# A change to a kernel

A Trainium2 kernel in raw Bass for eight cores. Each change is traced through the code before it is run; then its result is given, and at the end why.

## The inputs

The reference program's inputs, by name, type and shape, before any split over the cores:

~~~text
x: float32 [2, 1024, 256]
cond_1024: float32 [2, 256]
L0_cond_W: float32 [512, 512]
L0_cond_W_b: float32 [512]
L0_cond_U: float32 [512, 256]
L0_cond_U_b: float32 [256]
L0_attn_Wq: float32 [1024, 128]
L0_attn_Wk: float32 [256, 128]
L0_attn_Wv: float32 [256, 128]
L0_attn_Wo: float32 [256, 1024]
L0_attn_q_phase_angle: float32 [16]
L0_attn_alibi_log_slopes: float32 [16]
L0_cond2_W1: float32 [256, 256]
L0_cond2_b1: float32 [256]
L0_cond2_W2: float32 [256, 256]
L0_cond2_b2: float32 [256]
L0_ffn_Wg: float32 [8, 256]
L0_ffn_bg: float32 [8]
L0_ffn_W1: float32 [8, 64, 256]
L0_ffn_W2: float32 [8, 256, 64]
~~~

## The kernel

This version passes the check below. Parts that the changes do not touch are left out, as marked.

~~~python
from contextlib import ExitStack
import concourse.bass as bass
import numpy as np
from concourse import mybir
F32 = mybir.dt.float32
F16 = mybir.dt.float16
U32 = mybir.dt.uint32
I32 = mybir.dt.int32
ACT = mybir.ActivationFunctionType
ALU = mybir.AluOpType
AX = mybir.AxisListType
P = 128
B, T, D = 2, 1024, 256
CORES = 8
STRIPES = CORES // B
ROWS = T // STRIPES
KT = D // P
G3 = 3 * D
GT = G3 // P
WSCALE = 64.0
# ... lines 21 to 28 stand in the diff
IC = INNER // P
NB = T // P
KEY_CHUNKS = P // STEPS
QW = P // STRIPES
HALF_T = T // 2
SCORE_SCALE = HD ** -0.5
POS_SCALE = 16.0
# ... lines 36 to 42 left out
EXPERTS, RANK = 8, 64
ER = EXPERTS * RANK
MT = ER // P
QB = ROWS // P
FFN_SCALE = 2.0
# ... lines 48 to 50 left out
def build(nc, ins, out):
    with ExitStack() as ctx:
        def sb(name, shape, dt=F32):
            return ctx.enter_context(nc.sbuf_tensor(name, shape, dt))
        kept = Kept()
        kept.ident = sb("ident", [P, P])
        kept.ident16 = sb("ident16", [P, P], F16)
        kept.big_ident, kept.ident_by_key = sb("big_ident", [P, P], F16), sb("ident_by_key", [P, P], F16)
        kept.hist_hi, kept.hist_lo = (sb(name, [P, KT, NB, STEPS, KEY_CHUNKS], F16) for name in ("hist_hi", "hist_lo"))
        kept.stripe_is = sb("stripe_is", [P, STRIPES])
        kept.x_rows = sb("x_rows", [P, KT, ROWS])
        kept.wq_hi, kept.wq_lo = sb("wq_hi", [P, INNER], F16), sb("wq_lo", [P, INNER], F16)
        kept.wkv_hi, kept.wkv_lo = sb("wkv_hi", [P, 2, GROUPS * HD], F16), sb("wkv_lo", [P, 2, GROUPS * HD], F16)
        kept.woT_hi, kept.woT_lo = sb("woT_hi", [P, IC, D], F16), sb("woT_lo", [P, IC, D], F16)
        kept.w1_hi, kept.w1_lo = sb("w1_hi", [P, KT, ER], F16), sb("w1_lo", [P, KT, ER], F16)
        kept.wg_hi, kept.wg_lo = sb("wg_hi", [P, KT, EXPERTS], F16), sb("wg_lo", [P, KT, EXPERTS], F16)
        kept.w2T_hi, kept.w2T_lo = sb("w2T_hi", [P, MT, D], F16), sb("w2T_lo", [P, MT, D], F16)
        kept.bg_wide = sb("bg_wide", [P, EXPERTS])
        kept.gate = sb("gate", [P, KT])
        kept.spread = sb("spread", [64, ER], F16)
        kept.expert_no = sb("expert_no", [P, EXPERTS])
        kept.mask_q = sb("mask_q", [P, P], F16)
        kept.mask_k = sb("mask_k", [P, QW], F16)
        kept.wo_raw, kept.w1_raw, kept.w2_raw = sb("wo_raw", [P, IC, D]), sb("w1_raw", [P, KT, ER]), sb("w2_raw", [P, MT, D])
        kept.wg_raw = sb("wg_raw", [P, KT, EXPERTS])
        kept.select = sb("select", [P, STRIPES, P], F16)
        kept.q_a = sb("q_a", [P, GROUPS, NB, REP, QW], F16)
        kept.k_a = sb("k_a", [P, GROUPS, T], F16)
        kept.v_hi, kept.v_lo = sb("v_hi", [P, NB, GROUPS, 2 * HD], F16), sb("v_lo", [P, NB, GROUPS, 2 * HD], F16)
# ... lines 80 to 83 left out
def gru_phase(nc, ctx, sems, ins, kept):
    def sb(name, shape, dt=F32):
        return ctx.enter_context(nc.sbuf_tensor(name, shape, dt))
    def sem(name):
        return sems.enter_context(nc.semaphore(name))
    w_hi, w_lo = sb("w_hi", [P, 2 * KT, G3], F16), sb("w_lo", [P, 2 * KT, G3], F16)
    bias = sb("bias", [P, GT])
    scaled_bias = sb("scaled_bias", [P, GT])
# ... lines 92 to 98 stand in the diff
    t32, t_hi, t_lo = sb("t32", wide), sb("t_hi", wide, F16), sb("t_lo", wide, F16)
# ... lines 100 to 127 stand in the diff
    x_in = [sem(f"x_in{c}") for c in range(2)]
    w_in = [[sem(f"w_in{n}_{part}") for part in ("W", "U")] for n in range(2)]
    angle_in, slope_in, small_in, bias_in, h0_in, wq_in, tables_in, stripe_in, rest_in, cond_in, late_in, ident_in, keys_in = (
        sem(name) for name in ("angle_in", "slope_in", "small_in", "bias_in", "h0_in", "wq_in", "tables_in", "stripe_in", "rest_in", "cond_in", "late_in", "ident_in", "keys_in"))
    warm_set, bias_set = sem("warm_set"), sem("bias_set")
    x_hi_set, x_split = [sem(f"x_hi_set{c}") for c in range(2)], sem("x_split")
    w_hi_set, w_split = sem("w_hi_set"), sem("w_split")
    xp_sums, xp_hi_set, xp_split = sem("xp_sums"), sem("xp_hi_set"), sem("xp_split")
    angles_set, sines_set, prepared, rotated = sem("angles_set"), sem("sines_set"), sem("prepared"), sem("rotated")
    slope_exp_set, part_hi_set = sem("slope_exp_set"), sem("part_hi_set")
    layer_sums, layer_act, layer_h = sem("layer_sums"), sem("layer_act"), sem("layer_h")
    start_set = sem("start_set")
    t_hi_set, t_lo_set, uh_hi_set, uh_lo_set = sem("t_hi_set"), sem("t_lo_set"), sem("uh_hi_set"), sem("uh_lo_set")
    rh_hi_set, rh_lo_set = sem("rh_hi_set"), sem("rh_lo_set")
    r_sum, u_sum, c_sum_set = sem("r_sum"), sem("u_sum"), sem("c_sum_set")
    r_set, u_set, c_set = sem("r_set"), sem("u_set"), sem("c_set")
    rh32_set, uh32_set, t32_set, h32_set = sem("rh32_set"), sem("uh32_set"), sem("t32_set"), sem("h32_set")
# ... lines 145 to 150 stand in the diff
    HALF_STEPS, HALF_CHUNKS = STEPS // 2, CHUNKS // 2
    R, U, C = 0, 1, 2
    LAYER_AT = 3
    early = [(wkv_raw[:, n, :], kept.wkv_hi[:, n, :], kept.wkv_lo[:, n, :]) for n in range(2)]
    for n in range(2):
        half, cols = slice(HEADS // 2 * n, HEADS // 2 * (n + 1)), slice(512 * n, 512 * (n + 1))
        early += [(wq_turned[:, half, :, :].rearrange("p h d x -> p (h d x)"), kept.wq_hi[:, cols], kept.wq_lo[:, cols])]
    TURNED = 2
    late = [(kept.wg_raw[:, :, :], kept.wg_hi[:, :, :])]
    late += [(kept.w1_raw[:, k, :], kept.w1_hi[:, k, :]) for k in range(KT)]
    late += [(kept.wo_raw[:, c:c + 2, :], kept.woT_hi[:, c:c + 2, :]) for c in range(0, IC, 2)]
    late += [(kept.w2_raw[:, c:c + 2, :], kept.w2T_hi[:, c:c + 2, :]) for c in range(0, MT, 2)]
    def in_blocks(state):
        return state.rearrange("p k (b j) -> p k b j", j=KEY_CHUNKS)
    def by_head(a, n):
# ... lines 166 to 171 stand in the diff
        more = engine.value_load(unsettled[0:1, 0:1], min_val=0, max_val=P)
        with engine.If(more > 0):
            with engine.Fori(0, 2 * CHUNKS):
                again = engine.value_load(unsettled[0:1, 0:1], min_val=0, max_val=P)
                with engine.If(again > 0):
                    one_pass()
                    engine.wait_ge(verdict[name], 1)
                    engine.sem_inc(verdict[name], -1)
# ... lines 180 to 184 left out
    def _(sp):
# ... lines 186 to 209 left out
        for to, name in ((ident_in_time, "big_ident"), (mask_q_in_time, "mask_q")):
            sp.dma_start(to[:, :], ins[name]).then_inc(keys_in, 16)
        for to, name in ((kept.big_ident, "big_ident"), (kept.mask_k, "mask_k"), (kept.spread, "spread")):
# ... lines 213 to 221 left out
    def _(pool):
        G = nc.gpsimd
        done = 0
        def step(op):
            nonlocal done
            op.then_inc(prepared, 1)
            done += 1
            pool.wait_ge(prepared, done)
# ... lines 230 to 232 left out
        for part in TURN:
# ... lines 234 to 268 left out
        def slopes():
# ... lines 270 to 272 left out
            rest, part = slope_rest[64:67, :], slope_part[64:67, :, :]
# ... lines 274 to 281 left out
            for j in range(HEADS // 2):
                g, first = divmod(2 * j, REP)
# ... lines 284 to 291 left out
        for j, (raw, hi, lo) in enumerate(early):
            pool.wait_ge(part_hi_set, j + 1)
            step(G.tensor_tensor(lo, raw, hi, ALU.subtract))
        pool.wait_ge(layer_act, 1)
        G.tensor_tensor(c_h[:, :], c_sum[:, :], c_sig[:, :], ALU.mult).then_inc(layer_h, 1)
        pool.wait_ge(layer_act, 2)
        step(G.tensor_scalar(kept.gate[:, :], kept.gate[:, :], 1.0, None, ALU.add))
        def history():
            for q in range(STEPS):
# ... lines 301 to 307 stand in the diff
        A = nc.scalar.activation
        act.dma_start(bias[:, :], ins["gru_bias"]).then_inc(bias_in, 16)
        act.dma_start(slope[64:67, :], ins["log_slope"].broadcast_to((3, HEADS))).then_inc(slope_in, 16)
        for name, at, part_in in zip(("W", "U"), W_PARTS, w_in[0]):
            act.dma_start(w_raw[:, 0:KT, at], ins[name][0:KT * P, :].rearrange("(k p) n -> p k n", p=P)).then_inc(part_in, 16)
        act.dma_start(h0T[:, :], ins["cond"]).then_inc(h0_in, 16)
        def weights_high(n, part):
            at = W_PARTS[part]
# ... lines 316 to 355 left out
        def layer(n, to):
# ... lines 357 to 359 left out
            for m in range(KT):
                if n == 0:
                    A(c_sum[:, m:m + 1], side_bank[:, m:m + 1], ACT.Identity, bias=c_bias[:, n, m:m + 1])
                last = A(to[:, m:m + 1], side_bank[:, m:m + 1], ACT.Sigmoid, bias=c_bias[:, n, m:m + 1])
            last.then_inc(layer_act, 1)
        def keep(q):
            act.wait_ge(h32_set, q + 1)
            A(kept.hist_hi[:, :, :, q, :], in_blocks(h32[q % 2][:, :, :]), ACT.Copy).then_inc(hist_hi_set, 1)
        def from_zero(l):
            act.wait_ge(u_sum, 1)
# ... lines 370 to 376 stand in the diff
            for q in range(cold, count):
                l = first + q
                act.wait_ge(r_sum, q + 1 - cold)
                A(r_gate[:, :, :], sums(r_bank, l), ACT.Sigmoid, scale=1 / WSCALE).then_inc(r_set, 1)
                act.wait_ge(u_sum, q + 1)
                A(u_not[q % 2][:, :, :], sums(u_bank, l), ACT.Sigmoid, scale=-1 / WSCALE)
                A(u_gate[q % 3][:, :, :], sums(u_bank, l), ACT.Sigmoid, scale=1 / WSCALE).then_inc(u_set, 1)
                act.wait_ge(c_sum_set, q + 1)
# ... lines 385 to 407 stand in the diff
        V = nc.vector
        def weights_low(n, part):
            at = W_PARTS[part]
            for k in range(KT * n, KT * (n + 1)):
                dve.wait_ge(w_hi_set, 2 * KT * n + KT * part + k % KT + 1)
                V.scalar_tensor_tensor(out=w_lo[:, k, at], in0=w_raw[:, k, at], scalar=WSCALE, in1=w_hi[:, k, at],
                                       op0=ALU.mult, op1=ALU.subtract).then_inc(w_split, 1)
# ... lines 415 to 441 left out
        def warm_up():
            last = WARM - 1
# ... lines 444 to 446 left out
            for q in range(1, WARM):
                before = h32[(q - 1) % 2][:, :, :]
# ... lines 449 to 460 left out
                V.tensor_tensor(t32[:, :, :], cand, u_not[q % 2][:, :, :], ALU.mult).then_inc(t32_set, 1)
                dve.wait_ge(uh32_set, q)
                dve.wait_ge(t32_set, q)
                if q < last:
                    V.tensor_tensor(h32[q % 2][:, :, :], t32[:, :, :], uh32[:, :, :], ALU.add).then_inc(h32_set, 1)
            V.tensor_tensor(t_hi[:, :, 1:CHUNKS], t32[:, :, 0:CHUNKS - 1], uh32[:, :, 0:CHUNKS - 1], ALU.add).then_inc(t_hi_set, 1)
            V.tensor_tensor(starts[0][:, :, 1:CHUNKS], t32[:, :, 0:CHUNKS - 1], uh32[:, :, 0:CHUNKS - 1], ALU.add).then_inc(start_set, 1)
            dve.sem_inc(c_set, -WARM)
# ... lines 469 to 475 stand in the diff
                if q:
                    dve.wait_ge(h32_set, q)
                dve.wait_ge(r_set, q + 1)
                V.tensor_tensor(rh_hi[:, :, :], r_gate[:, :, :], before, ALU.mult).then_inc(rh_hi_set, 1)
                if precise:
                    V.tensor_tensor(rh32[:, :, :], r_gate[:, :, :], before, ALU.mult).then_inc(rh32_set, 1)
                    dve.wait_ge(rh32_set, q + 1)
                    V.tensor_tensor(rh_lo[:, :, :], rh32[:, :, :], rh_hi[:, :, :], ALU.subtract).then_inc(rh_lo_set, 1)
                dve.wait_ge(u_set, q + 1)
                if q < last:
                    V.tensor_tensor(uh_hi[:, :, :], u_gate[q % 3][:, :, :], before, ALU.mult).then_inc(uh_hi_set, 1)
                V.tensor_tensor(uh32[:, :, :], u_gate[q % 3][:, :, :], before, ALU.mult).then_inc(uh32_set, 1)
                if precise and q < last:
                    dve.wait_ge(uh32_set, q + 1)
                    V.tensor_tensor(uh_lo[:, :, :], uh32[:, :, :], uh_hi[:, :, :], ALU.subtract).then_inc(uh_lo_set, 1)
                dve.wait_ge(c_set, q + 1)
                not_u = u_not[q % 2][:, :, :]
                if q < last:
                    V.tensor_tensor(t_hi[:, :, :], cand, not_u, ALU.mult).then_inc(t_hi_set, 1)
                V.tensor_tensor(t32[:, :, :], cand, not_u, ALU.mult).then_inc(t32_set, 1)
                dve.wait_ge(uh32_set, q + 1)
                dve.wait_ge(t32_set, q + 1)
                if precise and q < last:
# ... lines 499 to 504 stand in the diff
                        dve.wait_ge(decay_set, q - 1)
                    V.tensor_tensor(decay[:, :, :], decay[:, :, :] if q > 1 else u_gate[0][:, :, :], u_gate[q % 3][:, :, :], ALU.mult).then_inc(decay_set, 1)
            dve.wait_ge(h32_set, STEPS)
        def take_off(precise):
            for counted_up in (r_set, u_set, c_set, h32_set, uh32_set, t32_set):
                dve.sem_inc(counted_up, -STEPS)
            if precise:
# ... lines 512 to 518 stand in the diff
            dve.wait_ge(moved, moves + 1)
# ... lines 520 to 545 stand in the diff
            dve.wait_ge(verdict["dve"], 1)
            for name in ("pe", "act", "pool"):
                dve.sem_inc(verdict[name], 1)
# ... lines 549 to 554 stand in the diff
            dve.wait_ge(compared, 1)
            V.tensor_copy(t_hi[:, :, :], starts[-1][:, :, :]).then_inc(compared, 1)
            dve.wait_ge(compared, 2)
            dve.sem_inc(compared, -2)
            V.tensor_tensor(t_lo[:, :, :], starts[-1][:, :, :], t_hi[:, :, :], ALU.subtract).then_inc(t_lo_set, 1)
# ... lines 560 to 570 stand in the diff
        MM = nc.tensor.matmul
        def keep_warm(count):
            for _ in range(count):
                MM(banks[0][0:HD, 0:GROUPS * HD], kept.v_hi[:, 0, 0, HD:2 * HD], kept.v_hi[:, 0, :, HD:2 * HD], start=True, stop=True)
        pe.wait_ge(warm_set, 1)
        pe.wait_ge(x_in[0], 16)
        keep_warm(36)
# ... lines 578 to 591 left out
        pe.wait_ge(w_split, 4 * KT)
        pe.wait_ge(ident_in, 32)
        pe.wait_ge(xp_split, len(units))
        def input_parts(quad, inputs):
            for g, bank in enumerate((r_bank, u_bank, c_bank)):
                for m in range(KT):
# ... lines 598 to 610 stand in the diff
            for n in range(count):
                MM(dst[:, n % KT, :], w_hi[:, KT, g * D:g * D + P], zeros[:, :], start=False, stop=True, skip_group_check=True)
        def take(work, count):
            for _, _mm in zip(range(count), work):
                pass
# ... lines 616 to 628 stand in the diff
                    ahead = input_parts(l // QUAD + 1, inputs) if l + QUAD < STEPS else iter(())
                if q > cold:
                    pe.wait_ge(uh_hi_set, q - cold)
                    products(r_bank, l, R, uh_hi, both)
                    products(u_bank, l, U, uh_hi, both)
                    if precise:
                        pe.wait_ge(uh_lo_set, q)
# ... lines 636 to 658 left out
                take(ahead, share - share // 2)
                take(beside, 1)
            pe.sem_inc(t_hi_set, cold - count)
            pe.sem_inc(rh_hi_set, cold - count)
            pe.sem_inc(uh_hi_set, 1 + cold - count)
            if precise:
# ... lines 665 to 670 stand in the diff
            for n, (w, rhs) in enumerate(((c1T, h0T), (c2T, c_h))):
                if n == 0:
                    pe.wait_ge(cond_in, COND)
                    pe.wait_ge(h0_in, 16)
                else:
                    yield
# ... lines 677 to 684 left out
        def check():
            pe.wait_ge(counted, 1)
            pe.sem_inc(counted, -1)
            MM(side_bank[0:1, 0:1], apart[:, :], ones[:, :], start=True, stop=True).then_inc(verdict["dve"], 1)
        def last_pass():
            one_pass(True)
            check()
# ... lines 692 to 699 stand in the diff
        until_settled(pe, "pe", last_pass)
def attention_phase(nc, ctx, sems, out, kept):
    def sb(name, shape, dt=F32):
        return ctx.enter_context(nc.sbuf_tensor(name, shape, dt))
    def sem(name):
        return sems.enter_context(nc.semaphore(f"att_{name}"))
    ident, ident16, big_ident, ident_by_key = kept.ident, kept.ident16, kept.big_ident, kept.ident_by_key
    q_a, k_a, v_hi, v_lo = kept.q_a, kept.k_a, kept.v_hi, kept.v_lo
    q_b, k_b = sb("q_b", [P, GROUPS, NB, REP, QW], F16), sb("k_b", [P, GROUPS, T], F16)
    hist_hi, hist_lo = kept.hist_hi, kept.hist_lo
# ... lines 710 to 718 left out
    share = [sb(f"share{i}", [P, 2, P]) for i in range(2)]
# ... lines 720 to 726 left out
    first, second, either, lead, weight = (sb(name, [P, QB, EXPERTS]) for name in ("first", "second", "either", "lead", "weight"))
# ... lines 728 to 733 left out
    banks = [ctx.enter_context(nc.psum_tensor(f"att_bank{i}", [P, 512], F32)) for i in range(8)]
# ... lines 735 to 754 left out
    HALF_NB = NB // 2
# ... lines 756 to 762 left out
    SIDE_BANK = [4, 5, 6, 7, 5, 6, 7, 6, 7, 6, 7, 4]
# ... lines 764 to 773 left out
    beside = [[] for _ in tiles]
    before_tiles = [("max", i) for i in range(HALF_NB)] + [("row", 0)]
    for n, count in enumerate((3, 3, 2, 0, 1, 1, 2, 1, 1, 1, 1, 1, 1, 2) + (1,) * PER_GROUP * (GROUPS - 2)):
        done = HALF_NB + sum(op == "max" for ops in beside for op, _ in ops)
# ... lines 778 to 784 left out
    def max_width(i):
        _, qb, c = maxima[i]
        return min(HALF_T, P * (qb + 1 - HALF_NB * c))
    def first_block(t):
        _, half, kb = tiles[t]
# ... lines 790 to 799 left out
    def _(sp):
# ... lines 801 to 805 left out
    def _(pool):
        G = nc.gpsimd
# ... lines 808 to 832 left out
        for _ in late:
            pass
    @block.scalar
    def _(act):
        A = nc.scalar.activation
        A(table_out[:, :], ident[:, 0:1], ACT.Exp)
        def side_high(j):
            kind, n, c = sides[j]
            bank = banks[SIDE_BANK[j]]
            act.wait_ge(side_sums, j + 1)
            if kind == "v":
                A(v_hi[:, 2 * n:2 * n + 2, :, 0:HD], bank[:, :].rearrange("p (a g d) -> p a g d", a=2, g=GROUPS), ACT.Copy,
                  scale=1 / WSCALE).then_inc(side_hi, 1)
            else:
                for e in range(2):
# ... lines 848 to 850 left out
                    else:
                        A(q_a[0:HD, n, :, e:REP:2, :], rows.rearrange("p (b a i) -> p b a i", a=2, b=NB), ACT.Copy,
                          scale=1 / WSCALE).then_inc(side_hi, 1)
# ... lines 854 to 912 left out
    def _(dve):
        V = nc.vector
# ... lines 915 to 918 left out
        def side_low(j):
            kind, n, c = sides[j]
            bank = banks[SIDE_BANK[j]]
            at = slice(HALF_T * c, HALF_T * (c + 1))
            for e in range(PARTS[kind]):
                dve.wait_ge(side_hi, parts_before[j] + e + 1)
                if kind == "v":
                    to, of, high = v_lo[:, 2 * n:2 * n + 2, :, 0:HD], bank[:, :].rearrange("p (a g d) -> p a g d", a=2, g=GROUPS), v_hi[:, 2 * n:2 * n + 2, :, 0:HD]
                elif kind == "k":
                    to, of, high = k_b[0:HD, 2 * n + e, at], bank[HD * e:HD * (e + 1), :], k_a[0:HD, 2 * n + e, at]
                else:
                    to, of, high = (q_b[HD:P, n, :, e:REP:2, :],
# ... lines 931 to 950 left out
        def take(ops):
            for op, i in ops:
                if op == "max":
                    maximum(i)
                    if i + 1 in max_before:
                        peaks(max_before.index(i + 1) - 1)
        def normalize(g, half, steps=range(4)):
# ... lines 958 to 1006 left out
        V.scalar_tensor_tensor(out=logits[:, :, :], in0=l_bank[:, 0:QB * EXPERTS].rearrange("p (q e) -> p q e", q=QB), scalar=1 / WSCALE,
                               in1=kept.bg_wide[:, :].rearrange("p (a e) -> p a e", a=1).broadcast_to((P, QB, EXPERTS)),
                               op0=ALU.mult, op1=ALU.add).then_inc(router, 1)
        dve.wait_ge(router, 1)
        for q in range(QB):
            last = V.max(top[:, q, :], logits[:, q, :])
# ... lines 1013 to 1015 left out
        for q in range(QB):
            last = V.max_index(top_no[:, q, :], top[:, q, :], logits[:, q, :])
# ... lines 1018 to 1021 left out
        for q in range(QB):
            for n, to in enumerate((first, second)):
                last = V.tensor_scalar(to[:, q, :], kept.expert_no[:, :], top_no32[:, q, n:n + 1], FFN_SCALE / 2, ALU.is_equal, ALU.mult)
# ... lines 1025 to 1030 left out
        for to, done in ((weight_split16[:, :, 0:EXPERTS], weight_hi_set), (weight, weight_hi_set)):
# ... lines 1032 to 1052 left out
        MM, turn = nc.tensor.matmul, nc.tensor.transpose
# ... lines 1054 to 1159 left out
        def take(ops):
            for op, i in ops:
                (maximum if op == "max" else row)(i)
        def keep_warm(count, bank=s_bank[1]):
# ... lines 1164 to 1233 left out
    key_rows = np.zeros((P - HD, T), np.float16)
    key_rows[0:3] = POS_SCALE * np.arange(T)
    key_rows[32] = PEAK_SCALE
# ... lines 1237 to 1275 left out
~~~

## The check

Each version is built for the chip and then run in the instruction-level simulator with its race detector on. The run must end, and the outputs must be finite and agree with the reference within bounds. A version can fail by a data race, a semaphore race, a deadlock, NaN or inf, wrong values, a read of memory that it has not written, or a refusal by the build. The simulator fills memory that was never written with NaN and refuses most reads of bytes that still belong to an earlier tile.

## Change 1, to the kernel above

~~~diff
--- before.py
+++ after.py
@@ -21,8 +21,10 @@
 STEPS = 16
 CHUNKS = T // STEPS
 QUAD = 4
-WARM = 4
+WARM = 8
 AGREE = 2.0 ** -18
+SMALL = 2.0 ** -7
+UP = 1024.0
 HEADS, GROUPS, HD = 16, 4, 64
 REP = HEADS // GROUPS
 INNER = HEADS * HD
@@ -92,7 +94,7 @@
     h0T = sb("h0T", [P, KT])
     xp_hi, xp_lo = sb("xp_hi", [P, GT, STEPS, CHUNKS], F16), sb("xp_lo", [P, GT, STEPS, CHUNKS], F16)
     wide = [P, KT, CHUNKS]
-    starts = [sb(f"start{i}", wide) for i in range(4)]
+    starts = [sb(f"start{i}", wide) for i in range(3)]
     h32 = [sb(f"h32_{i}", wide) for i in range(2)]
     rh32, rh_hi, rh_lo = sb("rh32", wide), sb("rh_hi", wide, F16), sb("rh_lo", wide, F16)
     uh32, uh_hi, uh_lo = sb("uh32", wide), sb("uh_hi", wide, F16), sb("uh_lo", wide, F16)
@@ -100,28 +102,44 @@
     r_gate = sb("r_gate", wide)
     u_gate, u_not = [sb(f"u_gate{i}", wide) for i in range(3)], [sb(f"u_not{i}", wide) for i in range(2)]
     zeros = sb("zeros", [P, CHUNKS], F16)
+    path = sb("path", [P, KT, STEPS + 1, CHUNKS], F16)
+    off = sb("off", wide, F16)
+    off_r, off_rh, off_u, off_z, off_c = (sb(name, wide, F16) for name in ("off_r", "off_rh", "off_u", "off_z", "off_c"))
+    gap, ahead_of = sb("gap", wide), sb("ahead_of", wide)
+    off_sq = sb("off_sq", wide)
     decay, miss, move = sb("decay", wide), sb("miss", wide), sb("move", wide)
-    miss_sq = sb("miss_sq", [P, KT, CHUNKS - 1])
+    miss_sq = sb("miss_sq", [P, 2, KT, CHUNKS])
     worst = sb("worst", [P, 1])
     apart = sb("apart", [P, 1])
     ones = sb("ones", [P, 1])
     unsettled = sb("unsettled", [1, 1], I32)
     table_out = sb("table_out", [P, 1])
-    angle, whole_turns = sb("angle", [P, HEADS]), sb("whole_turns", [P, HEADS])
-    sin, half_sin, cos = sb("sin", [P, HEADS]), sb("half_sin", [P, HEADS]), sb("cos", [P, HEADS])
-    slope, slope_rest = sb("slope", [P, HEADS]), sb("slope_rest", [P, HEADS])
-    slope_part = sb("slope_part", [P, 3, HEADS], F16)
-    wq_raw = sb("wq_raw", [P, HEADS, HD // 2, 2])
-    wq_turned = sb("wq_turned", [P, HEADS, HD // 2, 2])
-    even, odd = sb("even", [P, HEADS // 2, HD // 2]), sb("odd", [P, HEADS // 2, HD // 2])
-    key_rows, ident_in_time, mask_q_in_time = sb("key_rows", [P, T], F16), sb("ident_in_time", [P, P], F16), sb("mask_q_in_time", [P, P], F16)
-    wkv_raw = sb("wkv_raw", [P, 2, GROUPS * HD])
-    c_bias = sb("c_bias", [P, 2, KT])
-    c_sum, c_sig, c_h = sb("c_sum", [P, KT]), sb("c_sig", [P, KT]), sb("c_h", [P, KT])
-    xT = sb("xT", [P, KT, T])
-    xT_hi, xT_lo = sb("xT_hi", [P, KT, STEPS, CHUNKS], F16), sb("xT_lo", [P, KT, STEPS, CHUNKS], F16)
-    w_raw = sb("w_raw", [P, 2 * KT, G3])
-    c1T, c2T = sb("c1T", [P, KT, D]), sb("c2T", [P, KT, D])
+    beginning = ExitStack()
+    def early_sb(name, shape, dt=F32):
+        return beginning.enter_context(nc.sbuf_tensor(name, shape, dt))
+    angle, whole_turns = early_sb("angle", [P, HEADS]), early_sb("whole_turns", [P, HEADS])
+    sin, half_sin, cos = early_sb("sin", [P, HEADS]), early_sb("half_sin", [P, HEADS]), early_sb("cos", [P, HEADS])
+    slope, slope_rest = early_sb("slope", [P, HEADS]), early_sb("slope_rest", [P, HEADS])
+    slope_part = early_sb("slope_part", [P, 3, HEADS], F16)
+    wq_raw = early_sb("wq_raw", [P, HEADS, HD // 2, 2])
+    wq_turned = early_sb("wq_turned", [P, HEADS, HD // 2, 2])
+    even, odd = early_sb("even", [P, HEADS // 2, HD // 2]), early_sb("odd", [P, HEADS // 2, HD // 2])
+    key_rows, ident_in_time, mask_q_in_time = early_sb("key_rows", [P, T], F16), early_sb("ident_in_time", [P, P], F16), early_sb("mask_q_in_time", [P, P], F16)
+    wkv_raw = early_sb("wkv_raw", [P, 2, GROUPS * HD])
+    c_bias = early_sb("c_bias", [P, 2, KT])
+    c_sum, c_sig, c_h = early_sb("c_sum", [P, KT]), early_sb("c_sig", [P, KT]), early_sb("c_h", [P, KT])
+    xT = early_sb("xT", [P, KT, T])
+    xT_hi, xT_lo = early_sb("xT_hi", [P, KT, STEPS, CHUNKS], F16), early_sb("xT_lo", [P, KT, STEPS, CHUNKS], F16)
+    w_raw = early_sb("w_raw", [P, 2 * KT, G3])
+    c1T, c2T = early_sb("c1T", [P, KT, D]), early_sb("c2T", [P, KT, D])
+    beginning.close()
+    steps_wide, four = [P, KT, STEPS, CHUNKS], [P, KT, QUAD, CHUNKS]
+    r_at, u_at, c_at = sb("r_at", steps_wide), sb("u_at", steps_wide), sb("c_at", steps_wide)
+    u_not_at, c_sq_at, rh_hi_at = sb("u_not_at", steps_wide, F16), sb("c_sq_at", steps_wide, F16), sb("rh_hi_at", steps_wide, F16)
+    by_r, by_u, by_c = sb("by_r", steps_wide, F16), sb("by_u", steps_wide, F16), sb("by_c", steps_wide, F16)
+    rest_up = sb("rest_up", [P, KT, STEPS + 1, CHUNKS], F16)
+    rh_at, rh_lo_at = [sb(f"rh_at{i}", four) for i in range(2)], [sb(f"rh_lo_at{i}", four, F16) for i in range(2)]
+    less_c, more_c, u_less, rest = sb("less_c", four), sb("more_c", four), sb("u_less", four), [sb(f"rest{i}", four) for i in range(2)]
     banks = [ctx.enter_context(nc.psum_tensor(f"gru_bank{i}", [P, 512], F32)) for i in range(8)]
     r_bank, u_bank, c_bank, cand_bank, side_bank = banks[0:2], banks[2:4], banks[4:6], banks[6], banks[7]
     cand = cand_bank[:, 0:KT * CHUNKS].rearrange("p (k j) -> p k j", k=KT)
@@ -145,6 +163,15 @@
     decay_set = sem("decay_set")
     hist_hi_set, hist_lo_set = sem("hist_hi_set"), sem("hist_lo_set")
     moved, compared, counted = sem("moved"), sem("compared"), sem("counted")
+    path_set, ends_set = sem("path_set"), sem("ends_set")
+    r4_sum, u4_sum, c4_sum, r4_set, u4_set, c4_set, c_sq_set = (sem(name) for name in (
+        "r4_sum", "u4_sum", "c4_sum", "r4_set", "u4_set", "c4_set", "c_sq_set"))
+    rh4_set, rh4_hi_set, rh4_lo_set, less_set, more_set, u_less_set, rest_set, rest_up_set, by_set = (sem(name) for name in (
+        "rh4_set", "rh4_hi_set", "rh4_lo_set", "less_set", "more_set", "u_less_set", "rest_set", "rest_up_set", "by_set"))
+    off_start_set, off_sum, off_r_sum, off_u_sum, off_c_sum = (sem(name) for name in (
+        "off_start_set", "off_sum", "off_r_sum", "off_u_sum", "off_c_sum"))
+    off_set, off_r_set, off_rh_set, off_u_set, off_z_set, off_c_set, off_kept, off_seen = (sem(name) for name in (
+        "off_set", "off_r_set", "off_rh_set", "off_u_set", "off_z_set", "off_c_set", "off_kept", "off_seen"))
     verdict = {name: sem(f"verdict_{name}") for name in ("pe", "act", "dve", "pool")}
     W_PARTS = (slice(0, 2 * D), slice(2 * D, G3))
     units = [(c, m) for c in range(2) for m in range(GT)]
@@ -166,6 +193,14 @@
         return a.rearrange("p (h a) -> p h a", a=1).broadcast_to((a.shape[0], a.shape[1], n))
     def sums(bank, l):
         return bank[(l // QUAD) % 2][:, :].rearrange("p (m q j) -> p m q j", m=KT, q=QUAD)[:, :, l % QUAD, :]
+    off_bank = [cand_bank, side_bank]
+    def off_at(n):
+        return off_bank[n % 2][:, :].rearrange("p (s k j) -> p s k j", s=4, k=KT)[:, n // 2 % 4, :, :]
+    def quad(a, n):
+        return a[:, :, QUAD * n:QUAD * (n + 1), :]
+    def four_sums(bank, n):
+        return bank[n % 2][:, :].rearrange("p (k q j) -> p k q j", k=KT, q=QUAD)
+    QUADS = STEPS // QUAD
     def until_settled(engine, name, one_pass):
         engine.wait_ge(verdict[name], 1)
         engine.sem_inc(verdict[name], -1)
@@ -301,7 +336,24 @@
                 pool.wait_ge(hist_hi_set, q + 1)
                 G.tensor_tensor(kept.hist_lo[:, :, :, q, :], in_blocks(h32[q % 2][:, :, :]), kept.hist_hi[:, :, :, q, :], ALU.subtract).then_inc(hist_lo_set, 1)
             pool.sem_inc(hist_hi_set, -STEPS)
-        history()
+        def history_from_path():
+            pool.wait_ge(path_set, 1 + STEPS)
+            pool.wait_ge(off_r_set, 1)
+            step(G.memset(miss_sq[:, :, :, :], 0.0))
+            for q in range(STEPS):
+                last = G.tensor_copy(kept.hist_hi[:, :, :, q, :], in_blocks(path[:, :, q + 1, :]))
+            step(last)
+        def sizes():
+            pool.wait_ge(off_start_set, 2)
+            step(G.tensor_scalar(off_sq[:, :, :], rest_up[:, :, 0, :], 1 / UP, None, ALU.mult))
+            step(G.tensor_tensor(miss_sq[:, 1, :, :], off_sq[:, :, :], off_sq[:, :, :], ALU.mult))
+            for q in range(STEPS - 1):
+                pool.wait_ge(off_kept, q + 1)
+                step(G.tensor_tensor(in_blocks(off_sq[:, :, :]), kept.hist_lo[:, :, :, q, :], kept.hist_lo[:, :, :, q, :], ALU.mult))
+                step(G.tensor_tensor(miss_sq[:, 1, :, :], miss_sq[:, 1, :, :], off_sq[:, :, :], ALU.add))
+            pool.sem_inc(off_seen, 1)
+        history_from_path()
+        sizes()
         until_settled(pool, "pool", history)
     @block.scalar
     def _(act):
@@ -370,7 +422,37 @@
             A(u_not[0][:, :, :], sums(u_bank, l), ACT.Sigmoid, scale=-1 / WSCALE)
             act.wait_ge(c_sum_set, 1)
             A(cand, sums(c_bank, l), ACT.Tanh, scale=1 / WSCALE).then_inc(c_set, 1)
-        def one_pass(first=0, beside=None, layers=None, kept_too=False):
+        def keep_path(q):
+            act.wait_ge(h32_set, q + 1)
+            A(path[:, :, q + 1, :], h32[q % 2][:, :, :], ACT.Copy).then_inc(path_set, 1)
+        def evaluate():
+            for n in range(QUADS + 2):
+                if n < QUADS:
+                    act.wait_ge(r4_sum, n + 1)
+                    A(quad(r_at, n), four_sums(r_bank, n), ACT.Sigmoid, scale=1 / WSCALE).then_inc(r4_set, 1)
+                    act.wait_ge(u4_sum, n + 1)
+                    A(quad(u_not_at, n), four_sums(u_bank, n), ACT.Sigmoid, scale=-1 / WSCALE)
+                    A(quad(u_at, n), four_sums(u_bank, n), ACT.Sigmoid, scale=1 / WSCALE).then_inc(u4_set, 1)
+                    act.wait_ge(rh4_set, n + 1)
+                    A(quad(rh_hi_at, n), rh_at[n % 2][:, :, :, :], ACT.Copy).then_inc(rh4_hi_set, 1)
+                if 1 <= n <= QUADS:
+                    act.wait_ge(c4_sum, n)
+                    A(quad(c_at, n - 1), four_sums(c_bank, n - 1), ACT.Tanh, scale=1 / WSCALE).then_inc(c4_set, 1)
+                    act.wait_ge(c4_set, n)
+                    A(quad(c_sq_at, n - 1), quad(c_at, n - 1), ACT.Square).then_inc(c_sq_set, 1)
+                if n >= 2:
+                    act.wait_ge(rest_set, n - 1)
+                    first = QUAD * (n - 2) + 1
+                    A(rest_up[:, :, first:first + QUAD, :], rest[n % 2][:, :, :, :], ACT.Copy, scale=UP).then_inc(rest_up_set, 1)
+        def linear_pass(number):
+            before = (STEPS + 1) * number
+            for l in range(STEPS + 1):
+                act.wait_ge(off_sum, before + l + 1)
+                if l < STEPS:
+                    A(off[:, :, :], off_at(l), ACT.Copy).then_inc(off_set, 1)
+                if number and l:
+                    A(kept.hist_lo[:, :, :, l - 1, :], in_blocks(off_at(l)), ACT.Copy, scale=1 / UP).then_inc(off_kept, 1)
+        def one_pass(first=0, beside=None, layers=None, kept_too=False, path_too=False):
             count, cold = STEPS - first, int(first > 0)
             if cold:
                 from_zero(first)
@@ -385,23 +467,28 @@
                 A(cand, sums(c_bank, l), ACT.Tanh, scale=1 / WSCALE).then_inc(c_set, 1)
                 if kept_too and q:
                     keep(q - 1)
+                if path_too and q:
+                    keep_path(q - 1)
                 if beside is not None:
                     next(beside, None)
                 if layers and q in layers:
                     layer(*layers[q])
             if kept_too:
                 keep(count - 1)
+            if path_too:
+                keep_path(count - 1)
             act.sem_inc(r_sum, cold - count)
             for counted_up in (u_sum, c_sum_set):
                 act.sem_inc(counted_up, -count)
         work = preparation()
         one_pass(STEPS - WARM, work)
         one_pass(0, work)
-        one_pass(0, work, {LAYER_AT + 5: (0, c_sig), LAYER_AT + 10: (1, kept.gate)})
-        one_pass(0, work)
+        one_pass(0, work, {LAYER_AT + 5: (0, c_sig), LAYER_AT + 10: (1, kept.gate)}, path_too=True)
+        evaluate()
         for _ in work:
             pass
-        one_pass(kept_too=True)
+        for number in range(2):
+            linear_pass(number)
         until_settled(act, "act", lambda: one_pass(kept_too=True))
     @block.vector
     def _(dve):
@@ -469,7 +556,83 @@
             for counted_up in (r_set, u_set, uh32_set, t32_set, h32_set):
                 dve.sem_inc(counted_up, 1 - WARM)
             dve.wait_ge(start_set, 2)
-        def steps(start, precise, with_decay=True, kept_too=False):
+        def evaluate():
+            for n in range(QUADS + 1):
+                if n < QUADS:
+                    dve.wait_ge(r4_set, n + 1)
+                    V.tensor_tensor(rh_at[n % 2][:, :, :, :], quad(r_at, n), quad(path, n), ALU.mult).then_inc(rh4_set, 1)
+                if n:
+                    m, after = n - 1, path[:, :, QUAD * (n - 1) + 1:QUAD * n + 1, :]
+                    dve.wait_ge(c4_set, n)
+                    if m:
+                        dve.wait_ge(by_set, 3 * m)
+                    V.tensor_tensor(less_c[:, :, :, :], quad(path, m), quad(c_at, m), ALU.subtract).then_inc(less_set, 1)
+                    V.tensor_tensor(more_c[:, :, :, :], quad(c_at, m), after, ALU.subtract).then_inc(more_set, 1)
+                if n < QUADS:
+                    dve.wait_ge(rh4_hi_set, n + 1)
+                    V.tensor_tensor(rh_lo_at[n % 2][:, :, :, :], rh_at[n % 2][:, :, :, :], quad(rh_hi_at, n), ALU.subtract).then_inc(rh4_lo_set, 1)
+                if n:
+                    dve.wait_ge(less_set, n)
+                    V.tensor_tensor(u_less[:, :, :, :], quad(u_at, m), less_c[:, :, :, :], ALU.mult).then_inc(u_less_set, 1)
+                    dve.wait_ge(c_sq_set, n)
+                    V.scalar_tensor_tensor(out=quad(by_c, m), in0=quad(c_sq_at, m), scalar=1.0, in1=quad(u_not_at, m), op0=ALU.subtract, op1=ALU.mult).then_inc(by_set, 1)
+                    dve.wait_ge(more_set, n)
+                    dve.wait_ge(u_less_set, n)
+                    if m >= 2:
+                        dve.wait_ge(rest_up_set, m - 1)
+                    V.tensor_tensor(rest[m % 2][:, :, :, :], u_less[:, :, :, :], more_c[:, :, :, :], ALU.add).then_inc(rest_set, 1)
+                    V.scalar_tensor_tensor(out=quad(by_u, m), in0=quad(u_at, m), scalar=1.0, in1=u_less[:, :, :, :], op0=ALU.subtract, op1=ALU.mult).then_inc(by_set, 1)
+                if n < QUADS:
+                    dve.wait_ge(rh4_set, n + 1)
+                    V.scalar_tensor_tensor(out=quad(by_r, n), in0=quad(r_at, n), scalar=1.0, in1=rh_at[n % 2][:, :, :, :], op0=ALU.subtract, op1=ALU.mult).then_inc(by_set, 1)
+        def linear_pass(number):
+            done = STEPS * number
+            for l in range(STEPS):
+                d = off_at(l)
+                dve.wait_ge(off_sum, (STEPS + 1) * number + l + 1)
+                V.scalar_tensor_tensor(out=off_r[:, :, :], in0=d, scalar=-1.0, in1=r_at[:, :, l, :], op0=ALU.mult, op1=ALU.mult).then_inc(off_r_set, 1)
+                dve.wait_ge(off_r_sum, done + l + 1)
+                V.scalar_tensor_tensor(out=off_rh[:, :, :], in0=sums(r_bank, l), scalar=1 / WSCALE, in1=by_r[:, :, l, :], op0=ALU.mult, op1=ALU.mult).then_inc(off_rh_set, 1)
+                V.tensor_tensor(off_u[:, :, :], d, u_at[:, :, l, :], ALU.mult).then_inc(off_u_set, 1)
+                dve.wait_ge(off_u_sum, done + l + 1)
+                V.scalar_tensor_tensor(out=off_z[:, :, :], in0=sums(u_bank, l), scalar=-1 / WSCALE, in1=by_u[:, :, l, :], op0=ALU.mult, op1=ALU.mult).then_inc(off_z_set, 1)
+                dve.wait_ge(off_c_sum, done + l + 1)
+                V.scalar_tensor_tensor(out=off_c[:, :, :], in0=sums(c_bank, l), scalar=1 / WSCALE, in1=by_c[:, :, l, :], op0=ALU.mult, op1=ALU.mult).then_inc(off_c_set, 1)
+            dve.wait_ge(off_sum, (STEPS + 1) * (number + 1))
+        def off_start(now):
+            V.tensor_tensor(t32[:, :, :], now[:, :, :], path[:, :, 0, :], ALU.subtract).then_inc(moved, 1)
+            dve.wait_ge(path_set, 1 + STEPS)
+            V.tensor_tensor(gap[:, :, 0:CHUNKS - 1], path[:, :, STEPS, 0:CHUNKS - 1], path[:, :, 0, 1:CHUNKS], ALU.subtract).then_inc(moved, 1)
+            dve.wait_ge(moved, moves + 1)
+            V.tensor_scalar(rest_up[:, :, 0, :], t32[:, :, :], UP, None, ALU.mult).then_inc(off_start_set, 1)
+        def aim(number):
+            dve.wait_ge(off_start_set, number + 1)
+            V.scalar_tensor_tensor(out=ahead_of[:, :, 0:CHUNKS - 1], in0=gap[:, :, 0:CHUNKS - 1], scalar=-UP, in1=rest_up[:, :, 0, 1:CHUNKS],
+                                   op0=ALU.mult, op1=ALU.add).then_inc(moved, 1)
+        def correct_off():
+            nonlocal moves
+            V.tensor_tensor(miss[:, :, 0:CHUNKS - 1], off_at(STEPS)[:, :, 0:CHUNKS - 1], ahead_of[:, :, 0:CHUNKS - 1], ALU.subtract).then_inc(moved, 1)
+            dve.wait_ge(moved, moves + 1)
+            for k in range(KT):
+                V.tensor_tensor_scan(move[:, k, 1:CHUNKS], decay[:, k, 0:CHUNKS - 1], miss[:, k, 0:CHUNKS - 1], 0.0, ALU.mult, ALU.add).then_inc(moved, 1)
+            moves += 1 + KT
+            dve.wait_ge(moved, moves)
+            V.tensor_tensor(rest_up[:, :, 0, :], rest_up[:, :, 0, :], move[:, :, :], ALU.add).then_inc(off_start_set, 1)
+        def compare_off():
+            ratio = (SMALL / (AGREE * UP)) ** 2
+            V.tensor_tensor(miss[:, :, 0:CHUNKS - 1], off_at(STEPS)[:, :, 0:CHUNKS - 1], ahead_of[:, :, 0:CHUNKS - 1], ALU.subtract).then_inc(compared, 1)
+            dve.wait_ge(compared, 1)
+            dve.wait_ge(off_seen, 1)
+            V.scalar_tensor_tensor(out=miss_sq[:, 0, :, 0:CHUNKS - 1], in0=miss[:, :, 0:CHUNKS - 1], scalar=ratio, in1=miss[:, :, 0:CHUNKS - 1],
+                                   op0=ALU.mult, op1=ALU.mult).then_inc(compared, 1)
+            dve.wait_ge(compared, 2)
+            V.tensor_reduce(worst[:, :], miss_sq[:, :, :, :].rearrange("p a k j -> p (a k j)"), AX.X, ALU.max).then_inc(compared, 1)
+            dve.wait_ge(compared, 3)
+            V.tensor_scalar(apart[:, :], worst[:, :], SMALL ** 2, None, ALU.is_gt).then_inc(counted, 1)
+            dve.sem_inc(compared, -3)
+            V.scalar_tensor_tensor(out=ends[:, :, :], in0=off_at(STEPS), scalar=1 / UP, in1=path[:, :, STEPS, :], op0=ALU.mult, op1=ALU.add).then_inc(ends_set, 1)
+            dve.wait_ge(ends_set, 1)
+        def steps(start, precise, with_decay=True, kept_too=False, path_too=False):
             last = STEPS - 1
             for q in range(STEPS):
                 before = h32[(q - 1) % 2][:, :, :] if q else start[:, :, :]
@@ -499,6 +662,8 @@
                     V.tensor_tensor(t_lo[:, :, :], t32[:, :, :], t_hi[:, :, :], ALU.subtract).then_inc(t_lo_set, 1)
                 if kept_too and q >= 2:
                     dve.wait_ge(hist_lo_set, q - 1)
+                if path_too and q >= 2:
+                    dve.wait_ge(path_set, q)
                 V.tensor_tensor(h32[q % 2][:, :, :], t32[:, :, :], uh32[:, :, :], ALU.add).then_inc(h32_set, 1)
                 if with_decay and q:
                     if q > 1:
@@ -512,7 +677,7 @@
                 dve.sem_inc(rh32_set, -STEPS)
         ends = h32[(STEPS - 1) % 2]
         moves = 0
-        def correct(was, now, precise):
+        def correct(was, now, last):
             nonlocal moves
             V.tensor_tensor(miss[:, :, 0:CHUNKS - 1], ends[:, :, 0:CHUNKS - 1], was[:, :, 1:CHUNKS], ALU.subtract).then_inc(moved, 1)
             dve.wait_ge(decay_set, STEPS - 1)
@@ -520,26 +685,24 @@
             for k in range(KT):
                 V.tensor_tensor_scan(move[:, k, 1:CHUNKS], decay[:, k, 0:CHUNKS - 1], miss[:, k, 0:CHUNKS - 1], 0.0, ALU.mult, ALU.add).then_inc(moved, 1)
             dve.wait_ge(moved, moves + 1 + KT)
-            V.tensor_tensor(t_hi[:, :, :], was[:, :, :], move[:, :, :], ALU.add).then_inc(t_hi_set, 1)
+            if not last:
+                V.tensor_tensor(t_hi[:, :, :], was[:, :, :], move[:, :, :], ALU.add).then_inc(t_hi_set, 1)
             V.tensor_tensor(now[:, :, :], was[:, :, :], move[:, :, :], ALU.add).then_inc(moved, 1)
             moves += 2 + KT
             dve.wait_ge(moved, moves)
-            if precise:
-                V.tensor_tensor(t_lo[:, :, :], now[:, :, :], t_hi[:, :, :], ALU.subtract).then_inc(t_lo_set, 1)
+            if not last:
+                V.tensor_tensor(path[:, :, 0, :], was[:, :, :], move[:, :, :], ALU.add).then_inc(path_set, 1)
             dve.sem_inc(decay_set, 1 - STEPS)
         def compare():
             V.tensor_tensor(miss[:, :, 0:CHUNKS - 1], ends[:, :, 0:CHUNKS - 1], starts[-1][:, :, 1:CHUNKS], ALU.subtract).then_inc(compared, 1)
             dve.wait_ge(compared, 1)
-            V.tensor_tensor(miss_sq[:, :, :], miss[:, :, 0:CHUNKS - 1], miss[:, :, 0:CHUNKS - 1], ALU.mult).then_inc(compared, 1)
+            V.tensor_tensor(miss_sq[:, 0, :, 0:CHUNKS - 1], miss[:, :, 0:CHUNKS - 1], miss[:, :, 0:CHUNKS - 1], ALU.mult).then_inc(compared, 1)
             dve.wait_ge(compared, 2)
-            V.tensor_reduce(worst[:, :], miss_sq[:, :, :].rearrange("p k j -> p (k j)"), AX.X, ALU.max).then_inc(compared, 1)
+            V.tensor_reduce(worst[:, :], miss_sq[:, 0, :, :].rearrange("p k j -> p (k j)"), AX.X, ALU.max).then_inc(compared, 1)
             dve.wait_ge(compared, 3)
             V.tensor_scalar(apart[:, :], worst[:, :], AGREE ** 2, None, ALU.is_gt).then_inc(counted, 1)
             dve.sem_inc(compared, -3)
         def conclude():
-            dve.wait_ge(hist_lo_set, STEPS)
-            dve.sem_inc(hist_lo_set, -STEPS)
-            take_off(True)
             dve.wait_ge(verdict["dve"], 1)
             dve.sem_inc(verdict["dve"], -1)
             V.tensor_copy(unsettled[:, :], side_bank[0:1, 0:1]).then_inc(verdict["dve"], 1)
@@ -549,6 +712,9 @@
         def last_pass():
             steps(starts[-1], True, with_decay=False, kept_too=True)
             compare()
+            dve.wait_ge(hist_lo_set, STEPS)
+            dve.sem_inc(hist_lo_set, -STEPS)
+            take_off(True)
             conclude()
         def again():
             V.tensor_copy(starts[-1][:, :, 1:CHUNKS], ends[:, :, 0:CHUNKS - 1]).then_inc(compared, 1)
@@ -560,11 +726,25 @@
             dve.sem_inc(t_hi_set, 1)
             last_pass()
         warm_up()
-        for i, (precise, next_precise) in enumerate(((False, False), (False, True), (True, True))):
-            steps(starts[i], precise)
-            take_off(precise)
-            correct(starts[i], starts[i + 1], next_precise)
-        last_pass()
+        for i in range(2):
+            steps(starts[i], False, path_too=(i == 1))
+            take_off(False)
+            correct(starts[i], starts[i + 1], i == 1)
+        off_start(starts[-1])
+        evaluate()
+        moves += 2
+        aim(0)
+        moves += 1
+        dve.wait_ge(by_set, 3 * QUADS)
+        linear_pass(0)
+        dve.wait_ge(moved, moves)
+        correct_off()
+        aim(1)
+        moves += 1
+        linear_pass(1)
+        dve.wait_ge(moved, moves)
+        compare_off()
+        conclude()
         until_settled(dve, "dve", again)
     @block.tensor
     def _(pe):
@@ -598,13 +778,13 @@
                     for i, xp in enumerate(inputs):
                         yield MM(bank[quad % 2][:, 256 * m:256 * (m + 1)], kept.ident16[:, :], xp[:, KT * g + m, QUAD * quad:QUAD * (quad + 1), :],
                                  start=(m == 0 and i == 0), stop=True, skip_group_check=True)
-        def products(bank, l, g, of, weights):
+        def products(bank, l, g, of, weights, fresh=False):
             dst = sums(bank, l)
             for k in range(KT):
                 for w in weights:
                     for m in range(KT):
                         mm = MM(dst[:, m, :], w[:, KT + k, g * D + m * P:g * D + (m + 1) * P], of[:, k, :],
-                                start=False, stop=True, skip_group_check=True)
+                                start=(fresh and m == k == 0), stop=True, skip_group_check=True)
             return mm
         def add_zeros(bank, l, g, count):
             dst = sums(bank, l)
@@ -616,13 +796,13 @@
         def one_pass(precise, inputs=(xp_hi, xp_lo), first=0, beside=iter(())):
             both = (w_hi, w_lo) if precise else (w_hi,)
             count, cold = STEPS - first, int(first > 0)
-            share = -(-KT * GT // 2 * len(inputs) // QUAD)
+            share = -(-KT * GT // 2 * len(inputs) // (QUAD - (first + cold) % QUAD))
             for n, mm in enumerate(input_parts(first // QUAD, inputs)):
                 if cold and n == 2 * KT * len(inputs) - 1:
                     mm.then_inc(u_sum, 1)
             if cold:
                 mm.then_inc(c_sum_set, 1)
-            ahead = iter(())
+            ahead = input_parts(first // QUAD + 1, inputs) if cold else iter(())
             for q in range(cold, count):
                 l = first + q
                 if l % QUAD == 0:
@@ -665,6 +845,84 @@
                 for counted_up in (t_lo_set, rh_lo_set):
                     pe.sem_inc(counted_up, -count)
                 pe.sem_inc(uh_lo_set, 1 - count)
+        def four_inputs(bank, n, g):
+            for m in range(KT):
+                for i, xp in enumerate((xp_hi, xp_lo)):
+                    MM(four_sums(bank, n)[:, m, :, :], kept.ident16[:, :], xp[:, KT * g + m, QUAD * n:QUAD * (n + 1), :],
+                       start=(m == 0 and i == 0), stop=True, skip_group_check=True)
+        def four_products(bank, n, g, of, weights):
+            for w in weights:
+                for k in range(KT):
+                    for m in range(KT):
+                        mm = MM(four_sums(bank, n)[:, m, :, :], w[:, KT + k, g * D + m * P:g * D + (m + 1) * P], of[:, k, :, :],
+                                start=False, stop=True, skip_group_check=True)
+            return mm
+        def evaluate():
+            pe.wait_ge(path_set, 1 + STEPS)
+            for n in range(QUADS + 1):
+                if n < QUADS:
+                    if n >= 2:
+                        pe.wait_ge(r4_set, n - 1)
+                        pe.wait_ge(u4_set, n - 1)
+                    four_inputs(r_bank, n, R)
+                    four_products(r_bank, n, R, quad(path, n), (w_hi, w_lo)).then_inc(r4_sum, 1)
+                    four_inputs(u_bank, n, U)
+                    four_products(u_bank, n, U, quad(path, n), (w_hi, w_lo)).then_inc(u4_sum, 1)
+                if n:
+                    if n >= 3:
+                        pe.wait_ge(c4_set, n - 2)
+                    four_inputs(c_bank, n - 1, C)
+                    pe.wait_ge(rh4_hi_set, n)
+                    four_products(c_bank, n - 1, C, quad(rh_hi_at, n - 1), (w_hi, w_lo))
+                    pe.wait_ge(rh4_lo_set, n)
+                    four_products(c_bank, n - 1, C, rh_lo_at[(n - 1) % 2][:, :, :, :], (w_hi,)).then_inc(c4_sum, 1)
+        def rest_products(n):
+            skip = int(n == 0)
+            for k in range(KT):
+                for m in range(KT):
+                    yield MM(four_sums(r_bank, n)[:, m, skip:, :], w_hi[:, KT + k, R * D + m * P:R * D + (m + 1) * P],
+                             rest_up[:, k, QUAD * n + skip:QUAD * (n + 1), :], start=(m == k == 0), stop=True, skip_group_check=True)
+        def add_off(n, part):
+            return MM(off_at(n), kept.ident16[:, :], part, start=False, stop=True, skip_group_check=True)
+        def linear_pass(number):
+            done = STEPS * number
+            pe.wait_ge(rest_up_set, 1)
+            for _ in rest_products(0):
+                pass
+            pe.wait_ge(off_start_set, number + 1)
+            start = rest_up[:, :, 0, :]
+            MM(off_at(0), kept.ident16[:, :], start, start=True, stop=True, skip_group_check=True).then_inc(off_sum, 1)
+            products(r_bank, 0, R, start, (w_hi,)).then_inc(off_r_sum, 1)
+            for l in range(STEPS):
+                fresh = l % QUAD == 0
+                if fresh and l + QUAD < STEPS:
+                    pe.wait_ge(rest_up_set, l // QUAD + 2)
+                    ahead = rest_products(l // QUAD + 1)
+                if l:
+                    pe.wait_ge(off_c_set, done + l)
+                    add_off(l, off_c[:, :, :]).then_inc(off_sum, 1)
+                    products(r_bank, l, R, off_c, (w_hi,)).then_inc(off_r_sum, 1)
+                take(ahead, 1)
+                pe.wait_ge(off_r_set, done + l + 1)
+                products(c_bank, l, C, off_r, (w_hi,), fresh)
+                pe.wait_ge(off_set, done + l + 1)
+                products(u_bank, l, U, off, (w_hi,), fresh).then_inc(off_u_sum, 1)
+                pe.wait_ge(off_rh_set, done + l + 1)
+                products(c_bank, l, C, off_rh, (w_hi,)).then_inc(off_c_sum, 1)
+                n = l + 1
+                if number and l:
+                    pe.wait_ge(off_kept, l)
+                MM(off_at(n), kept.ident16[:, :], rest_up[:, :, n, :], start=(n // 2 % 4 == 0), stop=True, skip_group_check=True)
+                pe.wait_ge(off_u_set, done + l + 1)
+                add_off(n, off_u[:, :, :])
+                if n < STEPS:
+                    products(r_bank, n, R, off_u, (w_hi,))
+                pe.wait_ge(off_z_set, done + l + 1)
+                add_off(n, off_z[:, :, :])
+                if n < STEPS:
+                    products(r_bank, n, R, off_z, (w_hi,))
+            pe.wait_ge(off_c_set, done + STEPS)
+            add_off(STEPS, off_c[:, :, :]).then_inc(off_sum, 1)
         def layers():
             for _ in range(LAYER_AT):
                 yield
@@ -692,8 +950,9 @@
         one_pass(False, (xp_hi,), STEPS - WARM)
         one_pass(False, (xp_hi,))
         one_pass(False, beside=layers())
-        one_pass(True)
-        one_pass(True)
+        evaluate()
+        linear_pass(0)
+        linear_pass(1)
         keep_warm(8)
         check()
         keep_warm(8)
~~~

### Trace

1. Hunks in order.
 - Constants: WARM 4 to 8; SMALL and UP added.
 - Buffers: `starts` drops to 3; `path`, `off*`, `gap`, `ahead_of` and `off_sq` are new; `miss_sq` becomes [P,2,KT,CHUNKS]. Early tensors move to a stack closed before `r_at` ... `rest` are allocated.
 - Semaphores: `path_set`, `ends_set`, the r4/u4/c4 family and the off_* family.
 - Helpers: `off_at` over cand_bank and side_bank, `quad`, `four_sums`.
 - Pool: `history_from_path`, `sizes`.
 - ACT: `keep_path`, `evaluate`, `linear_pass`; pass list shortened.
 - DVE: `evaluate`, `linear_pass`, `off_start`, `aim`, `correct_off`, `compare_off`; `steps(path_too)`; `correct(last)`; `take_off` moved from `conclude` to `last_pass`.
 - PE: `fresh`, a new `share`, early `ahead`, `evaluate`, `rest_products`, `linear_pass`.

2. Freed memory. Could `r_at` and the rest land on early tensors still in use? DVE's first write there is `rest_up[:, :, 0, :]`, after `dve.wait_ge(path_set, 1 + STEPS)`. That count includes ACT's copies of the third pass, the last of which follows `layer(1, kept.gate)` at q = 13. Layer 1 needs c_h, which Pool makes after its `early` loop, each step of which waits on `prepared`. So Pool's raw reads, PE's c1T and c2T reads and ACT's c_bias reads come before. What `work` still holds when `evaluate()` starts on ACT is in omitted lines. The visible readers close.

3. Partial warm pass. first = 8, cold = 1, so q = 1..7 and l = 9..15. `share` divides by QUAD - 9 % 4 = 3, and l = 9, 10, 11 are three steps before the quad at 12. `ahead = input_parts(3, ...)` starts at once, into banks [1] of the pairs, while quad 2 is in [0]. At l = 12, `l + QUAD < STEPS` is false, so `ahead` becomes empty after its three shares. With one input KT*GT//2 is 6, share 2, and 3*2 = 6 matmuls cover 3 banks by KT. It closes.

4. `path` counts. In `correct(..., last=False)` for i = 0, DVE writes path slot 0 and increments `path_set` to 1. ACT's `keep_path(q)` adds one each. In `steps`, q = 2 waits for `path_set` 2: slot 0 plus `keep_path(0)`, so h32[0] may be rewritten. At q = 9 it waits for 9, which is `keep_path(7)`, the reader of h32[1]. At q = 15 it waits for 15, which is `keep_path(13)`. The data reuse is guarded.

5. End of that pass. ACT's last lines are `if path_too: keep_path(count - 1)`, with `act.wait_ge(h32_set, q + 1)`, so h32_set >= 16. Before it `keep_path(14)` needs h32_set >= 15. DVE ends `steps` with `dve.wait_ge(h32_set, STEPS)` and then calls `take_off(False)`, which does `dve.sem_inc(counted_up, -STEPS)` over r_set, u_set, c_set, h32_set. Does any DVE wait between them prove that ACT has passed both waits? The last wait on `path_set` was for 15, so only `keep_path(13)` is proven. `c_set` 16 proves the Tanh of q = 15, but both `keep_path(14)` and `keep_path(15)` come after that Tanh on ACT. `decay_set` and `moved` are DVE's own.

6. The same point on values. DVE's h32 add for q = 15 brings h32_set to 16. Then ACT's wait for 16 and DVE's subtraction of 16 are both enabled, with no edge from the former to the latter. If the subtraction lands first, ACT waits for 16 at 0. The next `path_set` wait, `dve.wait_ge(path_set, 1 + STEPS)` in `off_start`, comes after `take_off` and `correct`, so it orders nothing here; with the wait missed it would never be met, and the run would hang. On a usual schedule ACT is already waiting and gets through, but the decrement remains unordered with the wait.

7. Was this guarded before? In the old `kept_too` pass, `conclude` did `dve.wait_ge(hist_lo_set, STEPS)` ahead of `take_off(True)`. Pool's hist_lo follows hist_hi, which follows ACT's h32_set wait, so the subtraction was ordered. The change keeps that order in `last_pass`, but the new i = 1 pass calls `take_off(False)` with no counterpart. In the old passes without `kept_too` the printed code shows only DVE waiting on h32_set. The suspicion stands: a semaphore race.

8. ACT's first wait of that pass. Could `keep_path(0)` be met by the 16 left from the pass before? It comes after Tanh q = 1, whose sums need rh and uh of the new pass from DVE, issued after the first `take_off`. It closes.

9. `evaluate`. n = 0: PE fills r_bank[0] and u_bank[0] after `path_set` 17, so ACT's old bank reads are over. n = 2 reuses [0] after r4_set 1 and u4_set 1. c_bank[0] is reused at n = 3 after c4_set 1. rh_at[0] is rewritten by DVE at n = 2 after r4_set 3, which follows ACT's high copy for n = 0; the other readers of it are DVE's own, and DVE's wait for less_set 1 at n = 1 covers them. rh_lo_at[0] is rewritten at n = 2 after c4_set 2, so PE's products of quad 0 are complete. At m = 2, rest[0] waits for rest_up_set 1. These close.

10. `linear_pass` banks. l = 0 uses cand_bank slot 0, l = 1 side_bank slot 0, l = 8 cand_bank slot 0 with a fresh start, l = 16 cand_bank slot 0 again. PE writes n = l + 1 in the other bank. After `off_sum` l + 1, however, ACT's `A(off, off_at(l), ACT.Copy)` and DVE's `off_r` both read the same bank with nothing between them. The Trainium skill's PSUM page counts ScalarE and VectorE reads of one bank and quadrant together as a collision, reads against reads included. This is a second hazard, later in the run; whether the check counts two reads is not printed.

11. Operands. `off_rh`, `off_z` and `off_c` take one PSUM input each; Pool's new operations touch only SBUF; matmul outputs are at most 256 columns of fp32. `compare_off` waits for `off_seen` before reading the memset `miss_sq`, so its slots are written. These are legal.

12. Ranking. The earliest fault is at the end of the third pass: the subtraction from h32_set is not ordered with ACT's waits for 15 and 16. It is missing on every schedule as an ordering, though it hangs only on some. The two-engine bank reads come later. The forecast is a report of a semaphore race on h32_set.

Verdict before the run: it fails with a semaphore race (chance of passing: 13 in 100).

### Result

The version failed with a semaphore race.

~~~text
SemaphoreRace: DVE (I-1760) decrements semaphore 154:h32_set from 16 to 0 and is not ordered after Activation (I-811)'s wait for it >= 15, which this update can make false again: on hardware the wait may pass before that, after it, or never.
~~~

## Trying a fix

Steps 5 and 6 found this. DVE's I-1760 is the `-STEPS` on h32_set (semaphore 154) in `take_off(False)` for i = 1; Activation's I-811, waiting for 15, is in `keep_path(14)`. A wait for all 17 counts of path_set before `take_off` covers both late waits.

~~~diff
--- before.py
+++ after.py
@@ -729,4 +729,6 @@
         for i in range(2):
             steps(starts[i], False, path_too=(i == 1))
+            if i == 1:
+                dve.wait_ge(path_set, 1 + STEPS)
             take_off(False)
             correct(starts[i], starts[i + 1], i == 1)
~~~

The 17 is one count for path slot 0 and sixteen from ACT's copies, the last issued after its wait for h32_set 16, so the subtraction follows every wait. ACT's copies depend only on counts already raised, so no cycle arises. The remaining risks are hidden ones: `off` and `off_r` reading one PSUM bank from two engines, early tensors still used by left-out lines, and the output values. Chance of passing: 66 in 100.

The patched version failed with a data race.

~~~text
PsumBankConflict: PSUM bank conflict (core 0): DVE READ(gru_bank6) and the earlier Activation READ(gru_bank6) both use PSUM bank 6, partitions 0-31, and nothing orders them: the earlier instruction is Activation instruction #266 and engine DVE is only synchronized with Activation instructions through #263. Two engines may not access one 2048-byte PSUM bank within the same 32-partition quadrant at the same time, reads included and whether or not their bytes overlap (here partitions 0-127 on Activation and 0-127 on DVE): the bank is one single-ported RAM per partition and the hardware does not arbitrate. On trn2 the NEFF runs to completion and NRT reports TRAINIUM_NC_ERROR_TYPE_PSUM_COLLISION (NRT_EXEC_COMPLETED_WITH_ERR, code 1004), a colliding read can return corrupted data and a colliding Activation or DVE write is mostly dropped; measured for every pairing of a PE write, an Activation read or write and a DVE read or write in one block, clean across quadrants and across banks. Order the two with a semaphore wait, or put them on different banks. (neuron-cc's scheduler fences such pai
~~~

### A second try, on top of the first

The first cause held and its patch closed it: the h32_set race is gone, and the second hazard, in step 10, now shows. gru_bank6 is `cand_bank`. DVE is synchronized with Activation through #263, by count the Square of the last quad. The two `rest_up` copies are #264 and #265, so #266 is the copy from `off_at(0)` to `off`. DVE's `off_r` waits for the same off_sum count and nothing orders the two reads. The slip recurs at each l, in the second pass with the hist_lo copies too, and at l = 16 with `compare_off`. DVE has to wait for off_set and, in the second pass, off_kept. Waiting in DVE's `linear_pass` covers `off_u`, `compare_off` and `ends` as well. ACT's next reads of that bank already follow PE, which waited for DVE's results.

~~~diff
--- before.py
+++ after.py
@@ -591,4 +591,7 @@
                 d = off_at(l)
                 dve.wait_ge(off_sum, (STEPS + 1) * number + l + 1)
+                dve.wait_ge(off_set, done + l + 1)
+                if number and l:
+                    dve.wait_ge(off_kept, l)
                 V.scalar_tensor_tensor(out=off_r[:, :, :], in0=d, scalar=-1.0, in1=r_at[:, :, l, :], op0=ALU.mult, op1=ALU.mult).then_inc(off_r_set, 1)
                 dve.wait_ge(off_r_sum, done + l + 1)
@@ -600,4 +603,6 @@
                 V.scalar_tensor_tensor(out=off_c[:, :, :], in0=sums(c_bank, l), scalar=1 / WSCALE, in1=by_c[:, :, l, :], op0=ALU.mult, op1=ALU.mult).then_inc(off_c_set, 1)
             dve.wait_ge(off_sum, (STEPS + 1) * (number + 1))
+            if number:
+                dve.wait_ge(off_kept, STEPS)
         def off_start(now):
             V.tensor_tensor(t32[:, :, :], now[:, :, :], path[:, :, 0, :], ALU.subtract).then_inc(moved, 1)
~~~

Each pass raises off_set by 16 and the second raises off_kept by 16, so every new wait can be met. ACT's copies need only off_sum, which PE has already raised, so no cycle forms. DVE's reads then follow all of ACT's on the same slot, at l = 16 too. What may still show is early memory reused under left-out lines, or values out of bounds. Chance of passing: 72 in 100.

The patched version passed the check.

The run confirms both repairs in simulation; the patched version was not run on a chip. The first patch cures the race on h32_set and the second the bank conflict. The waits for `off_kept` keep ACT's `hist_lo` copy ahead of `off_r`, and at l = 16 ahead of `compare_off`. The bank, 6 for even l and 7 for odd l, needs some order there; for l below 16 an order after `off_u` would do too. That #264 and #265 are the `rest_up` copies is a guess: it assumes that `for _ in work:` issues nothing between them and #266.

## Why change 1 failed

The rule for the first fault comes from the message: a decrement must be ordered after each wait that it can make false again. In the earlier kernel ACT's kept pass was protected by `dve.wait_ge(hist_lo_set, STEPS)` before `take_off(True)`.

The rule for the second, from the PSUM message and the Trainium skill's PSUM page: two engines may not use one bank in the same quadrant at the same time, two reads included. A count that releases both readers does not order them.

A chip would be exposed to the first fault too: if the reset lands first, ACT, and then DVE at 17, wait for ever (not run).

The trace in hindsight. Steps 5 and 6 decided the first result, and step 7 correctly named the lost protection.

Step 10's second hazard was real as well. It left open whether the check counts two reads; the run after the first patch shows that it does.

Step 2 left the rest of ACT's `work` open because its lines are left out. The patched version passed, so the check found no conflict there, though those lines stay unseen.

To carry over. When an engine gains waits on a semaphore that another engine later subtracts from, check that the subtraction follows something the waiting engine signals after its last wait, such as the full copy count rather than one trailing by two. When one count releases two engines to the same PSUM bank and quadrant, order them against each other, even if both only read.
